# A change to a kernel

A Trainium2 kernel in raw Bass. Each change is traced through the code before it is run; then its result is given, and at the end why.

## The inputs

From the reference program:

~~~python
kernel_name = 'mk_recurrent_d1_jaxref_r8_e1f749'
~~~

The reference program's inputs, by name, type and shape:

~~~text
L0_attn_hidden_states: float32 [4, 256, 512]
L0_attn_in_proj_w: float32 [18560, 512]
L0_attn_conv_w: float32 [10240, 1, 4]
L0_attn_conv_b: float32 [10240]
L0_attn_dt_bias: float32 [128]
L0_attn_D: float32 [128]
L0_attn_norm_w: float32 [8192]
L0_attn_out_proj_w: float32 [512, 8192]
L0_ffn_gate_w: float32 [16, 512]
L0_ffn_u: float32 [896, 512]
L0_ffn_g: float32 [896, 512]
L0_ffn_d: float32 [512, 896]
~~~

## The kernel

This version passes the check below. Parts that the changes do not touch are left out, as marked.

~~~python
from contextlib import ExitStack
import numpy as np
import concourse.bass as bass
from concourse import mybir
ALU = mybir.AluOpType
ACT = mybir.ActivationFunctionType
F32 = mybir.dt.float32
F32R = mybir.dt.float32r
U32 = mybir.dt.uint32
P = 128
T = 1024
H = 512
KT = H // P
NH, HD = 128, 64
G = 8
GH = NH // G
NTT = T // P
NX = 10
NGP = 8
NOP = 8
GROUP_PIECES = NX + NGP + NOP
NE, FI = 16, 56
NF = NE * FI // P
NCP = NX * 5
EPS = 1e-5
STG = 4
WXS = 3
PHASE1 = [[("x", 0, m) for m in range(3, NX)], [("x", 1, m) for m in range(3, NX)]]
GATE_PIECES = [("g", 0, i) for i in range(NGP)]
OUT_PIECES = [("o", 0, i) for i in range(NOP)]
SEQ = []
for _i, _x in enumerate(PHASE1[0]):
    SEQ += [_x, GATE_PIECES[_i]]
SEQ += [GATE_PIECES[7]]
SEQ += OUT_PIECES + [("x", 1, m) for m in range(3)]
SEQ += PHASE1[1]
SEQ += [("x", 2, m) for m in range(3)]
POS = {p: i for i, p in enumerate(SEQ)}
NPIECE = len(SEQ)
assert NPIECE % STG == 0
DTV = 4 + 2 * G
INIT = 12
AHEAD = 3
C_ID, C_TRI, C_NGT, C_A, C_IOTA, C_RC, CW = 0, 128, 512, 640, 768, 784, 784 + 1024
def constants():
    c = np.zeros((P, CW), np.float32)
    i = np.arange(P)
    le = (i[:, None] <= i[None, :]).astype(np.float32)
    c[:, C_ID:C_ID + P] = np.eye(P)
    c[:, C_TRI:C_TRI + 3 * P] = np.concatenate([le, np.ones((P, P)), le], 1)
    c[:, C_NGT:C_NGT + P] = -(i[:, None] > i[None, :]).astype(np.float32)
    c[:, C_A:C_A + NH] = -(np.arange(NH) + 1)
    c[:, C_IOTA:C_IOTA + NE] = np.arange(NE)
    rc = np.zeros((P, 2, 4, P), np.float32)
    for part in range(2):
        for h in range(4):
            rc[2 + 4 * part + h, :, h, :] = -1.0
    c[:, C_RC:C_RC + 1024] = rc.reshape(P, 1024)
    return c
def selector():
    return (np.arange(NE)[:, None] == np.arange(NE * FI)[None, :] // FI).astype(np.float32)
def build(nc, hid, wstream, wdt, cparams, nweight, dtb, dvec, rw, consts, sel, out):
    with ExitStack() as ctx:
        def sb(name, shape, dt=F32):
            return ctx.enter_context(nc.sbuf_tensor(name, shape, dt))
        def psum(name, shape):
            return ctx.enter_context(nc.psum_tensor(name, shape, F32))
        def sem(name):
            return ctx.enter_context(nc.semaphore(name))
        cs_rows = nc.dram_tensor("cs_rows", [2, NTT, NH, P], F32).ap()
        cs_cols = nc.dram_tensor("cs_cols", [4, 2, NH, 3, P], F32).ap()
        dt_scr = nc.dram_tensor("dt_scr", [P, G, 2, P], F32).ap()
        xT_hi = sb("xT_hi", [P, KT, T], F32R)
        xT_lo = sb("xT_lo", [P, KT, T], F32R)
        stg = sb("stg", [P, STG, H])
        wx_hi = sb("wx_hi", [P, WXS, KT, P], F32R)
        wx_lo = sb("wx_lo", [P, WXS, KT, P], F32R)
        wg_hi = sb("wg_hi", [P, 2, KT, H], F32R)
        wg_lo = sb("wg_lo", [P, 2, KT, H], F32R)
        wo_hi = sb("wo_hi", [P, NOP, H], F32R)
        wo_lo = sb("wo_lo", [P, NOP, H], F32R)
        acc = sb("acc", [P, NTT, H])
        xdt = sb("xdt", [P, 4, GH * HD])
        bc = sb("bc", [P, 2, H])
        gm = sb("gm", [P, 2, 3, P])
        decay = sb("decay", [P, 2, 3, 4, P])
        rowt = [sb(f"rowt{i}", [NE, 2, 4, P], F32R) for i in range(2)]
        colt = [sb(f"colt{i}", [10, 3, P], F32R) for i in range(2)]
        conv = sb("conv", [P, 3, H])
        th = sb("th", [P, 2, H])
        xc = sb("xc", [P, 2, H])
        yg = sb("yg", [P, 2, 2, GH * HD])
        yT_hi = sb("yT_hi", [P, NOP, P], F32R)
        yT_lo = sb("yT_lo", [P, NOP, P], F32R)
        cst = sb("cst", [P, C_A])
        dtg = sb("dtg", [P, 2, NTT, GH])
        cpar = sb("cpar", [P, NCP])
        cps = sb("cps", [P, NX, 5])
        nwt = sb("nwt", [P, NOP])
        junk = sb("junk", [P, H], mybir.dt.bfloat16)
        ssq = sb("ssq", [P, 2, 2, 2])
        msq = sb("msq", [P, 2, 2])
        rstd = sb("rstd", [P, 2, 2])
        mhalf = sb("mhalf", [P, NTT])
        st6 = sb("st6", [P, NTT, 6])
        mv2 = sb("mv2", [P, NTT, 2])
        ident_b = sb("ident_b", [P, P], mybir.dt.bfloat16)
        mask_b = sb("mask_b", [P, P], mybir.dt.bfloat16)
        ident = cst[:, C_ID:C_ID + P]
        tri3 = cst[:, C_TRI:C_TRI + 3 * P]
        ngt = cst[:, C_NGT:C_NGT + P]
        pj = [psum(f"pj{i}", [P, H]) for i in range(2)]
        seg = psum("seg", [P, 3, H])
        xbank = [pj[0][:, :], pj[1][:, :], seg[:, 2, :]]
        gbank = [pj[1][:, :], pj[0][:, :]]
        yb = psum("yb", [P, H])
        tb = psum("tb", [P, H])
        ob = psum("ob", [P, H])
        fbank = [[pj[0][:, :], pj[1][:, :]], [seg[:, 0, :], seg[:, 1, :]]]
        tbank = [tb[:, :], yb[:, :], ob[:, :]]
        names = """consts tail pw xn_st xn_v xn_p xn xn_T xT_hi xT_lo wdt_hi wdt_lo pdt dt_raw dt_T z sp_a sp_e sp_l dtv dt_scr cs_p
            cs_hi cs_lo scr init hi lo cpar cps nw dtload pj tap conv tanh silu xt xdt bc_prod gm
            segs exp w y xD u sg yg sq ms rstd yT yhi ylo o acc frl rt_q rt_c rt_p rt_e rt_d rt_x rt_s rt_T
            rt_hi rt_lo selr fp fth fa fhi flo fo fot fr outs xre""".split()
        S = {n: sem("s_" + n) for n in names}
        s_load = [sem(f"s_load{i}") for i in range(STG)]
        s_hid = [sem(f"s_hid{i}") for i in range(NTT)]
        s_rc = [sem(f"s_rc{i}") for i in range(2)]
        def grown(g, half, per, k):
            return g * (2 * per) + (half * per + k)
        def at(g, half, per, k):
            return grown(g, half, per, k) + 1
        def pieces_until(g, p):
            if p[0] == "x" and p[1] == 0 and p[2] < AHEAD:
                return g * NPIECE + (p[2] + 1)
            return g * NPIECE + (AHEAD + POS[p] + 1)
        def piece_source(g, p):
            kind, half, i = p
            if kind == "x":
                return (g + half // 2) * GROUP_PIECES + i
            return g * GROUP_PIECES + (i + (NX if kind == "g" else NX + NGP))
        def piece_dest(p, hi_lo):
            kind, _, i = p
            if kind == "x":
                return (wx_hi, wx_lo)[hi_lo][:, i % WXS].rearrange("p k c -> p (k c)")
            if kind == "g":
                return (wg_hi, wg_lo)[hi_lo][:, i // KT, i % KT, :]
            return (wo_hi, wo_lo)[hi_lo][:, i, :]
        FFN0 = G * GROUP_PIECES
        K0 = AHEAD + G * NPIECE - AHEAD
        FSEQ = [("x", 0, i) for i in range(2 * NF)] + [("o", 0, i) for i in range(NF)] \
            + [("x", 1, i) for i in range(2 * NF)]
        FPOS = {p: i for i, p in enumerate(FSEQ)}
        def f32(ap):
            return ap.bitcast(F32)
        block = ctx.enter_context(nc.Block())
        dA = decay[:, 0].rearrange("p b h l -> p (b h l)")[:, 0:NTT * NH].rearrange("p (t h) -> p t h", t=NTT)
        dtall = xdt[:, 0]
        tmp1 = xdt[:, 1]
        tmp2 = xdt[:, 2]
        ygf = yg[:, :, :, :].rearrange("p a b c -> p (a b c)")
        drg = ygf[:, 0:2 * G * P].rearrange("p (g a x) -> p g a x", g=G, a=2)
        wdt_raw = ygf[:, 2048:2048 + H]
        dtb_t = ygf[:, 2560:2560 + NH]
        d_t = gm[:, 0, 0, :]
        extra = ygf[:, 2816:2816 + (C_RC - C_A)]
        rcr = conv[0:10, 0:2].rearrange("p a b -> p (a b)")
        cs_hi_t = wg_hi[:, 0].rearrange("p k c -> p (k c)")[:, 0:12 * P].rearrange("p (t l) -> p t l", t=12)
        cs_lo_t = wg_lo[:, 0].rearrange("p k c -> p (k c)")[:, 0:12 * P].rearrange("p (t l) -> p t l", t=12)
        hT_hi = wg_hi[:, :, :, :].rearrange("p a k c -> p (a k) c")
        hT_lo = wg_lo[:, :, :, :].rearrange("p a k c -> p (a k) c")
        wT_hi = yT_hi[0:NE].rearrange("p a b -> p (a b)")
        wT_lo = yT_lo[0:NE].rearrange("p a b -> p (a b)")
        selraw = decay[0:NE, 0].rearrange("p b h l -> p (b h l)")[:, 0:NE * FI]
        rw_raw = bc[:, 0, 0:KT * NE]
        rt = gm[:, :, :, :].rearrange("p a b c -> p (a b c)")
        le = rt[:, 0:128].rearrange("p (t e) -> p t e", t=NTT)
        mx8 = rt[:, 128:192].rearrange("p (t e) -> p t e", t=NTT)
        ix8 = rt[:, 192:256].rearrange("p (t e) -> p t e", t=NTT)
        ixf = rt[:, 256:320].rearrange("p (t e) -> p t e", t=NTT)
        den = rt[:, 320:328]
        rden = rt[:, 328:336]
        w2 = rt[:, 336:352].rearrange("p (t e) -> p t e", t=NTT)
        wr = rt[:, 352:480].rearrange("p (t e) -> p t e", t=NTT)
        iota = rt[:, 496:512]
        rwh = wg_hi[:, 1, 3, 0:KT * NE].rearrange("p (k e) -> p k e", k=KT)
        rwl = wg_lo[:, 1, 3, 0:KT * NE].rearrange("p (k e) -> p k e", k=KT)
        wr1 = rt[:, 512:640].rearrange("p (t e) -> p t e", t=NTT)
        sel_all = rowt[0][:, :, :, :].rearrange("k c h l -> k (c h l)")
        @block.sync
        def _(sp):
            for i in range(NTT):
                nc.sync.dma_start(acc[:, i, :], hid[i * P:(i + 1) * P, :]).then_inc(s_hid[i], 16)
                if i == 0:
                    nc.sync.dma_start(cst[:, :], consts[:, 0:C_A]).then_inc(S["consts"], 16)
# ... lines 196 to 210 left out
            sp.wait_ge(S["scr"], 8 * 16)
            sp.wait_ge(S["init"], INIT)
            def load_piece(g, p):
                k = AHEAD + POS[p]
                sp.wait_ge(S["lo"], g * NPIECE + max(k - STG + 1, 1))
                nc.sync.dma_start(stg[:, k % STG, :],
                                  wstream[bass.ds(piece_source(g, p), 1)].rearrange("o p c -> (o p) c")
                                  ).then_inc(s_load[k % STG], 16)
            def load_exponents(g, half, n):
                b, q = n // 4, n % 4
                bb = 2 * half + b
                sp.wait_ge(S["segs"], at(g, half, 8, max(n - 1, 0)))
                h0 = g * GH + 4 * q
                nc.sync.dma_start(f32(rowt[n % 2][0:2]), cs_rows[:, 2 * bb:2 * bb + 2, bass.ds(h0, 4), :]
                                  ).then_inc(s_rc[n % 2], 16)
                for part in range(2):
                    nc.sync.dma_start(f32(colt[n % 2][2 + 4 * part:6 + 4 * part]),
                                      cs_cols[bb, part, bass.ds(h0, 4), :, :]).then_inc(s_rc[n % 2], 16)
            with nc.sync.Fori(0, G) as g:
                for half in range(2):
# ... lines 231 to 233 left out
                    for p in SEQ[lo:hi]:
                        load_piece(g, p)
                        if half == 0 and p == SEQ[3]:
                            sp.wait_ge(S["dt_scr"], 16)
                            sp.wait_ge(S["xD"], at(g, 0, 8, 0))
                            nc.sync.dma_start(dtg[:, :, :, :].rearrange("p a t h -> p (a t h)"),
                                              dt_scr[:, bass.ds(g, 1)].rearrange("p o a x -> p (o a x)")
                                              ).then_inc(S["dtload"], 16)
                    if half == 0:
                        sp.wait_ge(S["ylo"], at(g, 0, 8, 4))
                        nc.sync.dma_start(nwt[:, :], nweight[bass.ds(g, 1)].rearrange("o p c -> (o p) c")
                                          ).then_inc(S["nw"], 16)
# ... lines 246 to 257 left out
            sp.wait_ge(S["y"], at(G, 0, 8, 0))
            nc.sync.dma_start(rw_raw, rw).then_inc(S["frl"], 16)
            nc.sync.dma_start(selraw, sel).then_inc(S["frl"], 16)
            nc.sync.dma_start(iota, consts[:, C_IOTA:C_IOTA + NE]).then_inc(S["frl"], 16)
            sp.wait_ge(S["xD"], at(G, 0, 8, 0))
            for i in range(NTT):
                nc.sync.dma_start(xdt[:, i // 2, (i % 2) * H:(i % 2 + 1) * H], hid[i * P:(i + 1) * P, :]
# ... lines 265 to 270 left out
            for i in range(NTT):
                sp.wait_ge(S["fr"], 3 * (i + 1))
                nc.sync.dma_start(out[i * P:(i + 1) * P, :], acc[:, i, :]).then_inc(S["outs"], 16)
            sp.wait_ge(S["outs"], 16 * NTT)
        @block.tensor
        def _(pe):
            for name in "pj xt bc_prod segs y yT o".split():
                nc.tensor.sem_inc(S[name], 1)
            def product(dst, hi_w, lo_w, hi_x, lo_x, first, last):
                nc.tensor.matmul(dst, hi_w, hi_x, start=first, stop=False)
                nc.tensor.matmul(dst, hi_w, lo_x, start=False, stop=False)
                return nc.tensor.matmul(dst, lo_w, hi_x, start=False, stop=last)
# ... lines 283 to 313 left out
            pe.wait_ge(S["cs_lo"], 3)
            pe.wait_ge(S["init"], INIT)
            def x_chunk(g, half, m):
                pe.wait_ge(S["lo"], pieces_until(g, ("x", half, m)))
                if m < 2:
                    pe.wait_ge(S["sg"], at(g, half, 8, 0))
                elif m == 2:
                    pe.wait_ge(S["exp"], at(g, half, 8, 0))
                else:
                    pe.wait_ge(S["conv"], at(g, half, 3 * NX, 3 * (m - 2)))
# ... lines 324 to 328 left out
            def x_turn(g, half, j):
                pe.wait_ge(S["silu"], at(g, half, NX, j + 3))
                if j == 0:
                    pe.wait_ge(S["u"], at(g, half, 8, 0))
                else:
                    pe.wait_ge(S["xdt"], at(g, half, 8, j))
                for t in range(4):
                    mm = nc.tensor.transpose(yb[:, t * P:(t + 1) * P], xc[:, j % 2, t * P:(t + 1) * P], ident)
                mm.then_inc(S["xt"], 1)
            def bc_products(g, half):
                pe.wait_ge(S["silu"], at(g, half, NX, 2))
                pe.wait_ge(S["exp"], at(g, half, 8, 0))
                for b in range(2):
                    t0 = 2 * b * P
                    nc.tensor.matmul(seg[:, b, 0:2 * P], bc[:, 0, t0:t0 + P], bc[:, 1, t0:t0 + 2 * P],
                                     start=True, stop=True)
                    mm = nc.tensor.matmul(seg[:, b, 2 * P:3 * P], bc[:, 0, t0 + P:t0 + 2 * P],
                                          bc[:, 1, t0 + P:t0 + 2 * P], start=True, stop=True)
                mm.then_inc(S["bc_prod"], 1)
            def exponents(g, half, n):
                if n == 0:
                    pe.wait_ge(S["gm"], at(g, half, 2, 2))
                    pe.wait_ge(S["conv"], at(g, half, 3 * NX, 27))
                pe.wait_ge(S["exp"], at(g, half, 8, n))
                pe.wait_ge(s_rc[n % 2], grown(g, half, 4 * 48, 48 * (n // 2 + 1)))
                for blk in range(3):
                    masked = blk != 1
                    mm = nc.tensor.matmul(seg[:, blk, :], colt[n % 2][:, blk, :],
                                          rowt[n % 2][0:10, min(blk, 1)].rearrange("k h l -> k (h l)"),
                                          start=True, stop=not masked)
                    if masked:
                        mm = nc.tensor.matmul(seg[:, blk, :].rearrange("p (h l) -> p h l", h=4), ident_b[:, :],
                                              mask_b[:, :].unsqueeze(1).to_broadcast([P, 4, P]),
                                              start=False, stop=True)
                mm.then_inc(S["segs"], 1)
            def gate_chunk(g, half, n):
                o, t = (n // 2) % 2, 4 * half + 2 * (n // 4) + n % 2
                if half == 0 and n in (0, 2):
                    pe.wait_ge(S["lo"], pieces_until(g, ("g", 0, 4 * o + 3)))
                if n < 2:
                    pe.wait_ge(S["conv"], at(g, half, 3 * NX, 3 * (8, 10)[n]))
                else:
                    pe.wait_ge(S["sg"], at(g, half, 8, n - 1))
                for k in range(KT):
                    mm = product(gbank[n % 2], xT_hi[:, k, t * P:(t + 1) * P], xT_lo[:, k, t * P:(t + 1) * P],
                                 wg_hi[:, o, k, :], wg_lo[:, o, k, :], k == 0, k == KT - 1)
                mm.then_inc(S["pj"], 1)
            def scan(g, half, n):
                b, q = n // 4, n % 4
                pe.wait_ge(S["w"], at(g, half, 8, n + 1))
                if n == 0:
                    pe.wait_ge(S["xdt"], at(g, half, 8, 8))
                else:
                    pe.wait_ge(S["u"], at(g, half, 8, n))
                for h in range(4):
                    cols = slice((4 * q + h) * HD, (4 * q + h + 1) * HD)
                    o0, o1 = slice(h * HD, (h + 1) * HD), slice(256 + h * HD, 256 + (h + 1) * HD)
                    nc.tensor.matmul(yb[:, o0], decay[:, n % 2, 0, h, :], xdt[:, 2 * b, cols], start=True, stop=True)
                    nc.tensor.matmul(yb[:, o1], decay[:, n % 2, 1, h, :], xdt[:, 2 * b, cols], start=True, stop=False)
                    mm = nc.tensor.matmul(yb[:, o1], decay[:, n % 2, 2, h, :], xdt[:, 2 * b + 1, cols],
                                          start=False, stop=True)
                mm.then_inc(S["y"], 1)
            def y_turn(g, half, b, done, c, r):
                if r == 0 and c == 0:
                    pe.wait_ge(S["yg"], at(g, half, 8, 4 if done else 0))
                pe.wait_ge(S["ylo"], at(g, half, 8, done + 2 * c + r))
                for i in range(4):
                    col = (4 * r + i) * P
                    mm = nc.tensor.transpose(tb[:, i * P:(i + 1) * P], yg[:, b, c, col:col + P], ident)
                mm.then_inc(S["yT"], 1)
            def out_proj(g, half, done, c, ks=range(NOP)):
                if ks[0] == 0:
                    pe.wait_ge(S["ylo"], at(g, half, 8, done + 2 * c + 2))
                    pe.wait_ge(S["acc"], at(g, half, 4, done // 2 + c))
                    if half == 0 and done:
                        pe.wait_ge(S["lo"], pieces_until(g, ("o", 0, 7)))
                for k in ks:
                    mm = product(ob[:, :], yT_hi[:, k, :], yT_lo[:, k, :], wo_hi[:, k, :], wo_lo[:, k, :],
                                 k == 0, k == NOP - 1)
                if ks[-1] == NOP - 1:
                    mm.then_inc(S["o"], 1)
# ... lines 410 to 443 left out
            pe.wait_ge(S["rt_lo"], 1)
            pe.wait_ge(S["exp"], at(G, 0, 8, 0))
            for i in range(2):
                tok = slice(i * H, (i + 1) * H)
                for k in range(KT):
                    mm = product(seg[0:NE, i, :], rwh[:, k, :], rwl[:, k, :], xT_hi[:, k, tok], xT_lo[:, k, tok],
                                 k == 0, k == KT - 1)
                mm.then_inc(S["rt_q"], 1)
            def experts_in(half, f, part):
                i = 2 * f + part
# ... lines 454 to 456 left out
                if e == 0:
                    pe.wait_ge(S["sg"], at(G, 0, 8, 0))
                if e >= 2:
                    pe.wait_ge(S["fa"], 3 * (e - 2) + 1 + part)
# ... lines 461 to 464 left out
            for c in range(2):
                y_turn(G, 0, 1, 0, c, 0)
                if c == 0:
                    pe.wait_ge(S["rt_c"], 2)
                    pe.wait_ge(S["u"], at(G, 0, 8, 0))
                    for i in range(NTT):
                        mm = nc.tensor.transpose(yb[:, i * NE:(i + 1) * NE],
                                                 xc[0:NE, i // 4, (i % 4) * P:(i % 4 + 1) * P], ident[0:NE, 0:NE])
                    mm.then_inc(S["rt_p"], 1)
                    experts_in(0, 0, 0)
                y_turn(G, 0, 1, 0, c, 1)
# ... lines 476 to 478 left out
            def expert_weights():
                pe.wait_ge(S["rt_s"], 1)
                pe.wait_ge(S["exp"], at(G, 0, 8, 0))
                for i in range(NTT):
                    mm = nc.tensor.transpose(seg[0:NE, i // 4, (i % 4) * P:(i % 4 + 1) * P], wr[:, i, :], ident)
                mm.then_inc(S["rt_T"], 1)
                pe.wait_ge(S["rt_hi"], 2)
                pe.wait_ge(S["rt_lo"], 2)
                pe.wait_ge(S["selr"], 1)
            for half in range(2):
# ... lines 489 to 500 left out
                pe.wait_ge(S["flo"], NF * (half + 1))
                pe.wait_ge(S["acc"], at(G, 0, 4, 2))
                if half == 0:
                    pe.wait_ge(S["lo"], K0 + FPOS[("o", 0, NF - 1)] + 1)
# ... lines 505 to 513 left out
        def _(act):
# ... lines 515 to 531 left out
            act.wait_ge(S["sp_a"], 1)
            nc.scalar.activation(tmp2, tmp1, ACT.Exp, scale=-1.0).then_inc(S["sp_e"], 1)
            act.wait_ge(S["sp_e"], 1)
            nc.scalar.activation(tmp1, tmp2, ACT.Ln, bias=1.0).then_inc(S["sp_l"], 1)
# ... lines 536 to 540 left out
            def split_hi(g, p, need_pj=None, need_o=None):
                k = AHEAD + POS[p]
                act.wait_ge(s_load[k % STG], g * (16 * NPIECE // STG) + 16 * (k // STG + 1))
                if need_pj is not None:
                    act.wait_ge(S["pj"], need_pj)
                if need_o is not None:
                    act.wait_ge(S["o"], need_o)
                nc.scalar.activation(piece_dest(p, 0), stg[:, k % STG, :], ACT.Copy).then_inc(S["hi"], 1)
            act.wait_ge(S["dtv"], DTV)
            nc.scalar.dma_start(dt_scr, drg).then_inc(S["dt_scr"], 16)
            act.wait_ge(S["init"], INIT)
            act.wait_ge(S["cs_hi"], 3)
            act.wait_ge(S["scr"], 8 * 16)
            def tap(g, half, m):
                act.wait_ge(S["pj"], at(g, half, 18, m + 1))
                act.wait_ge(S["silu"], at(g, half, NX, max(m - 2, 0)))
                if half == 0 and m == 0:
                    act.wait_ge(S["cps"], g + 1)
                nc.scalar.activation(conv[:, m % 3, :], xbank[m % 3], ACT.Identity,
                                     bias=cps[:, m, 4:5], scale=cps[:, m, 3:4]).then_inc(S["tap"], 1)
            def x_tanh(g, half, m):
                act.wait_ge(S["conv"], at(g, half, 3 * NX, 3 * (m + 1)))
                if m < 2:
                    act.wait_ge(S["yg"], at(g, half, 8, 0))
                else:
                    act.wait_ge(S["silu"], at(g, half, NX, m - 1))
                nc.scalar.activation(th[:, m % 2, :], conv[:, m % 3, :], ACT.Tanh).then_inc(S["tanh"], 1)
            def gate_tanh(g, half, n):
                act.wait_ge(S["pj"], at(g, half, 18, NX + n + 1))
                if n < 2:
                    act.wait_ge(S["silu"], at(g, half, NX, 9 + n))
                else:
                    act.wait_ge(S["yg"], at(g, half, 8, n - 1))
                nc.scalar.activation(th[:, n % 2, :], gbank[n % 2], ACT.Tanh, scale=0.5).then_inc(S["tanh"], 1)
            def decays(g, half, n):
                act.wait_ge(S["segs"], at(g, half, 8, n + 1))
                act.wait_ge(S["y"], at(g, half, 8, max(n - 1, 0)))
                nc.scalar.activation(decay[:, n % 2].rearrange("p b h l -> p (b h l)"),
                                     seg[:, :, :].rearrange("p b c -> p (b c)"), ACT.Exp).then_inc(S["exp"], 1)
            def square(g, half, n):
                b, o, c = n // 4, (n // 2) % 2, n % 2
                act.wait_ge(S["yg"], at(g, half, 8, n + 1))
                act.wait_ge(S["ms"], at(g, half, 4, 2 if b else 0))
                act.wait_ge(S["sq"], at(g, half, 8, n))
                nc.scalar.activation(junk[:, :], yg[:, b, c, o * H:(o + 1) * H], ACT.Square,
                                     accum_out=ssq[:, b, c, o:o + 1]).then_inc(S["sq"], 1)
            def y_hi(g, half, done, c, r):
                act.wait_ge(S["yT"], at(g, half, 8, done + 2 * c + r + 1))
                act.wait_ge(S["o"], at(g, half, 4, done // 2 + c))
                if half == 0 and done == 4:
                    act.wait_ge(S["nw"], 16 * g + 16)
                for i in range(4):
                    k = 4 * r + i
                    ins = nc.scalar.activation(yT_hi[:, k, :], tb[:, i * P:(i + 1) * P], ACT.Copy,
                                               scale=nwt[:, k:k + 1])
                ins.then_inc(S["yhi"], 1)
            with nc.scalar.Fori(0, G) as g:
                for half in range(2):
# ... lines 599 to 634 left out
                    square(g, half, 7)
            act.wait_ge(S["frl"], 48)
            act.wait_ge(S["sg"], at(G, 0, 8, 0))
            nc.scalar.activation(rwh.rearrange("p k e -> p (k e)"), rw_raw, ACT.Copy).then_inc(S["rt_hi"], 1)
            act.wait_ge(S["xt"], at(G, 0, 8, 0))
            for i in range(2):
                act.wait_ge(S["rt_q"], i + 1)
                nc.scalar.activation(xc[0:NE, i, :], seg[0:NE, i, :], ACT.Copy).then_inc(S["rt_c"], 1)
            y_hi(G, 0, 0, 0, 0)
            y_hi(G, 0, 0, 0, 1)
            act.wait_ge(S["rt_d"], 1)
            nc.scalar.activation(le, le, ACT.Exp).then_inc(S["rt_e"], 1)
            y_hi(G, 0, 0, 1, 0)
            y_hi(G, 0, 0, 1, 1)
            def ffn_split(kind, half, j):
                k = K0 + FPOS[(kind, half, j)]
                act.wait_ge(s_load[k % STG], 16 * (k // STG + 1))
                if kind == "x" and (half or j >= WXS):
                    prev = 2 * NF * half + j - WXS if j >= WXS else 2 * NF - 1
                    act.wait_ge(S["fp"], 3 * (prev // 2) + prev % 2 + 1)
                nc.scalar.activation(piece_dest((kind, 0, j), 0), stg[:, k % STG, :], ACT.Copy).then_inc(S["hi"], 1)
            act.wait_ge(S["yg"], at(G, 0, 8, 0))
            for half in range(2):
                for f in range(NF):
                    e = half * NF + f
                    act.wait_ge(S["fp"], 3 * e + 1)
                    if e >= 1:
                        act.wait_ge(S["fa"], 3 * e)
                    nc.scalar.activation(th[:, 0, :], fbank[e % 2][0], ACT.Tanh, scale=0.5).then_inc(S["fth"], 1)
                    if e == 0:
                        act.wait_ge(S["rt_T"], 1)
                        act.wait_ge(S["o"], at(G, 0, 4, 2))
                        nc.scalar.activation(wT_hi[:, :], seg[0:NE, 0:2, :].rearrange("p b c -> p (b c)"), ACT.Copy
# ... lines 668 to 689 left out
        def _(pool):
# ... lines 691 to 698 left out
            def split_lo(k_value, p, k):
                pool.wait_ge(S["hi"], k_value)
                nc.gpsimd.tensor_tensor(piece_dest(p, 1), stg[:, k % STG, :], f32(piece_dest(p, 0)),
                                        ALU.subtract).then_inc(S["lo"], 1)
            nc.gpsimd.memset(f32(wo_hi[:, 1:, :]), 0.0).then_inc(S["init"], 1)
            nc.gpsimd.memset(f32(wo_lo[:, 1:, :]), 0.0).then_inc(S["init"], 1)
            pool.wait_ge(S["xn_T"], NTT)
            nc.gpsimd.memset(acc[:, :, :], 0.0).then_inc(S["init"], 1)
            for k in range(AHEAD):
                split_lo(k + 1, ("x", 0, k), k)
            pool.wait_ge(S["dtv"], 3)
            pool.wait_ge(S["wdt_lo"], 1)
            nc.gpsimd.memset(yg[:, 1, :, :], 0.0).then_inc(S["init"], 1)
            pool.wait_ge(S["init"], INIT)
            def d_term(g, half, b, o):
                pool.wait_ge(S["xdt"], at(g, half, 8, 8))
                pool.wait_ge(S["yT"], at(g, half, 8, 4 if b else 0))
                pool.wait_ge(S["sq"], at(g, half, 8, 0))
                for c in range(2):
                    src = xdt[:, 2 * b + c, o * H:(o + 1) * H].rearrange("p (h d) -> p h d", d=HD)
                    r = dtg[:, 1, 4 * half + 2 * b + c, 8 * o:8 * o + 8].unsqueeze(2).to_broadcast([P, 8, HD])
                    nc.gpsimd.tensor_tensor(yg[:, b, c, o * H:(o + 1) * H].rearrange("p (h d) -> p h d", d=HD),
                                            src, r, ALU.mult).then_inc(S["xD"], 1)
            def inverse_rms(g, half, b):
                first = b == 1
                pool.wait_ge(S["ms"], at(g, half, 4, 2 if first else 4))
                pool.wait_ge(S["acc"], at(g, half, 4, 0))
                nc.gpsimd.tensor_tensor(rstd[:, b, :], msq[:, b, :], mhalf[:, 0:2], ALU.pow
                                        ).then_inc(S["rstd"], 1)
            with nc.gpsimd.Fori(0, G) as g:
                for half in range(2):
# ... lines 730 to 756 left out
        def _(dve):
            for name in "conv silu xdt gm w u sg yg ms ylo acc".split():
                nc.vector.sem_inc(S[name], 1)
            nc.vector.memset(ssq[:, :, :, :], 0.0).then_inc(S["init"], 1)
            nc.vector.memset(nwt[:, :], 1.0).then_inc(S["init"], 1)
            def tile_stats(i):
                dve.wait_ge(s_hid[i], 16)
                nc.vector.bn_stats(st6[:, i, :], acc[:, i, :]).then_inc(S["xn_st"], 1)
                dve.wait_ge(S["xn_st"], 2 * i + 1)
                nc.vector.bn_aggr(mv2[:, i, :], st6[:, i, :]).then_inc(S["xn_st"], 1)
                dve.wait_ge(S["xn_st"], 2 * i + 2)
                nc.vector.tensor_scalar(mv2[:, i, 1:2], mv2[:, i, 1:2], EPS, None, ALU.add).then_inc(S["xn_v"], 1)
            def tile_normalize(i):
                dve.wait_ge(S["xn_p"], i + 2)
                nc.vector.tensor_scalar(acc[:, i, :], acc[:, i, :], mv2[:, i, 0:1], mv2[:, i, 1:2],
                                        ALU.subtract, ALU.mult).then_inc(S["xn"], 1)
            def tile_lo(i):
                dve.wait_ge(S["xT_hi"], i + 1)
                sl = slice(i * P, (i + 1) * P)
                nc.vector.tensor_tensor(xT_lo[:, :, sl], tbank[i % 3].rearrange("p (k t) -> p k t", k=KT),
                                        f32(xT_hi[:, :, sl]), ALU.subtract).then_inc(S["xT_lo"], 1)
            for i in range(NTT + 3):
                if i < NTT:
                    tile_stats(i)
                if 1 <= i <= NTT:
                    tile_normalize(i - 1)
                if i >= 3:
                    tile_lo(i - 3)
            dve.wait_ge(S["wdt_hi"], 1)
            nc.vector.tensor_tensor(wo_lo[:, 0, :], wdt_raw, f32(wo_hi[:, 0, :]), ALU.subtract
                                    ).then_inc(S["wdt_lo"], 1)
            dve.wait_ge(S["consts"], 16)
            nc.vector.tensor_copy(ident_b[:, :], ident).then_inc(S["init"], 1)
            nc.vector.tensor_scalar(mask_b[:, :], tri3[:, 0:P], 1e9, -1e9, ALU.mult, ALU.add).then_inc(S["init"], 1)
            dve.wait_ge(S["tail"], 64)
            for i in range(2):
                nc.vector.tensor_copy(rowt[i][0:10].rearrange("k c h l -> k (c h l)"), rcr).then_inc(S["init"], 1)
                nc.vector.tensor_scalar(colt[i][:, :, :].rearrange("k c l -> k (c l)"), rcr[:, 0:3 * P], 0.0, 1.0,
                                        ALU.mult, ALU.add).then_inc(S["init"], 1)
            for i in range(2):
                dve.wait_ge(S["dt_T"], i + 1)
                nc.vector.tensor_tensor(dtall[:, 512 * i:512 * i + 512].rearrange("p (t h) -> p t h", t=4),
                                        seg[:, i, :].rearrange("p (t h) -> p t h", t=4),
                                        dtb_t.unsqueeze(1).to_broadcast([P, 4, NH]), ALU.add).then_inc(S["z"], 1)
            dve.wait_ge(S["sp_l"], 1)
            dve.wait_ge(S["z"], 2)
            nc.vector.scalar_tensor_tensor(out=tmp2, in0=dtall, scalar=0.0, in1=tmp1, op0=ALU.max, op1=ALU.add
                                           ).then_inc(S["dtv"], 1)
            dve.wait_ge(S["dtv"], 1)
            nc.vector.tensor_scalar(tmp1, tmp2, 0.001, 100.0, ALU.max, ALU.min).then_inc(S["dtv"], 1)
            dve.wait_ge(S["dtv"], 2)
            nc.vector.tensor_tensor(dA, tmp1.rearrange("p (t h) -> p t h", t=NTT),
# ... lines 809 to 816 left out
            for gi in range(G):
# ... lines 818 to 820 left out
                nc.vector.tensor_tensor(drg[:, gi, 1, :].rearrange("p (t h) -> p t h", t=NTT),
                                        tmp2.rearrange("p (t h) -> p t h", t=NTT)[:, :, hs],
                                        d_t[:, hs].unsqueeze(1).to_broadcast([P, NTT, GH]),
                                        ALU.mult).then_inc(S["dtv"], 1)
            def conv_taps(g, half, m):
                x = xbank[m % 3].rearrange("p (b t) -> p b t", b=2)
                y = conv[:, m % 3, :].rearrange("p (b t) -> p b t", b=2)
                dve.wait_ge(S["tap"], at(g, half, NX, m + 1))
                for s in (1, 2, 3):
                    if s > 1:
                        dve.wait_ge(S["conv"], at(g, half, 3 * NX, 3 * m + s - 1))
                    nc.vector.scalar_tensor_tensor(out=y[:, :, s:], in0=x[:, :, 0:256 - s],
                                                   scalar=cps[:, m, 3 - s:4 - s], in1=y[:, :, s:],
                                                   op0=ALU.mult, op1=ALU.add).then_inc(S["conv"], 1)
            def x_silu(g, half, m):
                dve.wait_ge(S["tanh"], at(g, half, 18, m + 1))
                dve.wait_ge(S["conv"], at(g, half, 3 * NX, 3 * m + 3))
                if m < 2:
                    dst = bc[:, m, :]
                    dve.wait_ge(S["bc_prod"], at(g, half, 1, 0))
                else:
                    dst = xc[:, m % 2, :]
                    dve.wait_ge(S["xt"], at(g, half, 8, max(m - 3, 0)))
                nc.vector.scalar_tensor_tensor(out=dst, in0=th[:, m % 2, :], scalar=1.0, in1=conv[:, m % 3, :],
                                               op0=ALU.add, op1=ALU.mult).then_inc(S["silu"], 1)
            def x_times_dt(g, half, j):
                dve.wait_ge(S["xt"], at(g, half, 8, j + 1))
                if j == 0:
                    if half == 0:
                        dve.wait_ge(S["dtload"], 16 * g + 16)
                    dve.wait_ge(S["y"], at(g, half, 8, 0))
                    dve.wait_ge(S["xD"], at(g, half, 8, 0))
                dt = dtg[:, 0, 4 * half:4 * half + 4, 2 * j:2 * j + 2].unsqueeze(3).to_broadcast([P, 4, 2, HD])
                nc.vector.tensor_tensor(xdt[:, :, j * P:(j + 1) * P].rearrange("p t (h d) -> p t h d", h=2),
                                        yb[:, :].rearrange("p (t h d) -> p t h d", t=4, h=2), dt, ALU.mult
                                        ).then_inc(S["xdt"], 1)
            def mask_products(g, half, b):
                dve.wait_ge(S["bc_prod"], at(g, half, 1, 1))
                dve.wait_ge(S["w"], at(g, half, 8, 0))
                nc.vector.tensor_tensor(gm[:, b].rearrange("p k l -> p (k l)"), seg[:, b, 0:3 * P], tri3, ALU.mult
                                        ).then_inc(S["gm"], 1)
            def block_weights(g, half, n):
                dve.wait_ge(S["exp"], at(g, half, 8, n + 1))
                if n == 0:
                    dve.wait_ge(S["gm"], at(g, half, 2, 2))
                d = decay[:, n % 2]
                nc.vector.tensor_tensor(d, d, gm[:, n // 4].unsqueeze(2).to_broadcast([P, 3, 4, P]), ALU.mult
                                        ).then_inc(S["w"], 1)
            def gate_silu(g, half, n):
                dve.wait_ge(S["tanh"], at(g, half, 18, NX + n + 1))
                nc.vector.scalar_tensor_tensor(out=th[:, n % 2, :], in0=th[:, n % 2, :], scalar=1.0,
                                               in1=gbank[n % 2], op0=ALU.add, op1=ALU.mult
                                               ).then_inc(S["sg"], 1)
            def add_scan(g, half, n):
                b, q = n // 4, n % 4
                dve.wait_ge(S["y"], at(g, half, 8, n + 1))
                dve.wait_ge(S["xD"], at(g, half, 8, 4 * b + 2 * (q // 2) + 2))
                dst = yg[:, b, :, q * 256:(q + 1) * 256]
                nc.vector.tensor_tensor(dst, yb[:, :].rearrange("p (c x) -> p c x", c=2), dst, ALU.add
                                        ).then_inc(S["u"], 1)
            def apply_gate(g, half, n):
                b, o, c = n // 4, (n // 2) % 2, n % 2
                dve.wait_ge(S["u"], at(g, half, 8, (n // 2) * 2 + 2))
                dve.wait_ge(S["sg"], at(g, half, 8, n + 1))
                dst = yg[:, b, c, o * H:(o + 1) * H]
                nc.vector.tensor_tensor(dst, dst, th[:, n % 2, :], ALU.mult).then_inc(S["yg"], 1)
            def mean_square(g, half, b):
                k = 0 if b == 1 else 2
                dve.wait_ge(S["sq"], at(g, half, 8, 0 if b == 1 else 4))
                dve.wait_ge(S["rstd"], at(g, half, 2, 0))
                nc.vector.tensor_tensor(msq[:, b, :], ssq[:, b, :, 0], ssq[:, b, :, 1], ALU.add).then_inc(S["ms"], 1)
                dve.wait_ge(S["ms"], at(g, half, 4, k + 1))
                nc.vector.tensor_scalar(msq[:, b, :], msq[:, b, :], 1.0 / (GH * HD), 4.0 * EPS, ALU.mult, ALU.add
                                        ).then_inc(S["ms"], 1)
            def y_lo(g, half, done, c, r):
                dve.wait_ge(S["yhi"], at(g, half, 8, done + 2 * c + r + 1))
                for i in range(4):
                    k = 4 * r + i
                    ins = nc.vector.scalar_tensor_tensor(out=yT_lo[:, k, :], in0=tb[:, i * P:(i + 1) * P],
                                                         scalar=nwt[:, k:k + 1], in1=f32(yT_hi[:, k, :]),
                                                         op0=ALU.mult, op1=ALU.subtract)
                ins.then_inc(S["ylo"], 1)
            def add_output(g, half, done, c):
                b = 0 if done else 1
                tile = 4 * half + c if done else (6 if half == 0 else 2) + c
                dve.wait_ge(S["o"], at(g, half, 4, done // 2 + c + 1))
                dve.wait_ge(S["rstd"], at(g, half, 2, 2 if done else 1))
                nc.vector.scalar_tensor_tensor(out=acc[:, tile, :], in0=ob[:, :], scalar=rstd[:, b, c:c + 1],
                                               in1=acc[:, tile, :], op0=ALU.mult, op1=ALU.add
                                               ).then_inc(S["acc"], 1)
            with nc.vector.Fori(0, G) as g:
                for half in range(2):
                    if half == 0:
                        dve.wait_ge(S["cpar"], 16 * g + 16)
                        dve.wait_ge(S["tap"], at(g, 0, NX, 0))
                        nc.vector.tensor_scalar(cps[:, :, :].rearrange("p m k -> p (m k)"), cpar[:, :], 0.5, None,
                                                ALU.mult).then_inc(S["cps"], 1)
                        dve.wait_ge(S["cps"], g + 1)
                    for m in range(NX):
# ... lines 920 to 962 left out
            def step(ins):
                steps[0] += 1
                ins.then_inc(S["rt_x"], 1)
                dve.wait_ge(S["rt_x"], steps[0])
            dve.wait_ge(S["frl"], 48)
            nc.vector.tensor_copy(sel_all[:, 0:NE * FI], selraw).then_inc(S["selr"], 1)
            y_lo(G, 0, 0, 0, 0)
            y_lo(G, 0, 0, 0, 1)
            logits = yb[:, 0:NTT * NE].rearrange("p (t e) -> p t e", t=NTT)
            dve.wait_ge(S["rt_p"], 1)
            for i in range(NTT):
                step(nc.vector.max(mx8[:, i, :], logits[:, i, :]))
# ... lines 975 to 991 left out
            nc.vector.tensor_tensor(wr, wr, wr1, ALU.add).then_inc(S["rt_s"], 1)
# ... lines 993 to 1027 left out
def kernel(**inputs):
# ... lines 1029 to 1032 left out
    def contraction_tiles(w):
        return w.T.reshape(KT, P, -1).transpose(1, 0, 2).reshape(P, -1)
# ... lines 1035 to 1069 left out
    args = [nc.dram_tensor(k, v.shape, mybir.dt.from_np(v.dtype), kind="ExternalInput").ap()
            for k, v in arrays.items()]
    out = nc.dram_tensor("out", (T, H), F32, kind="ExternalOutput").ap()
# ... lines 1073 to 1076 left out
~~~

## The check

Each version is built for the chip and then run in the instruction-level simulator with its race detector on. The run must end, and the outputs must be finite and agree with the reference within bounds. A version can fail by a data race, a semaphore race, a deadlock, NaN or inf, wrong values, a read of memory that it has not written, or a refusal by the build. The simulator fills memory that was never written with NaN and refuses most reads of bytes that still belong to an earlier tile. The race detector takes semaphore waits and drains, with what follows from them, as order. Queue order serves between TensorE's matmuls and transposes, except in the row-tile case below; on another engine it does not order a compute instruction's write after an earlier compute instruction's read, whatever the distance. It also counts as data races, when nothing orders them, two engines on one PSUM bank and 32-partition quadrant, reads included; two matmuls from different row tiles of one tiling mode into one bank and quadrant; and two Pool instructions in which different Q7 cores both read or both write the same 16 partitions, the cores being counted from each operand's start partition. A wait on an engine's compute instruction covers its earlier compute instructions. Most reads of SBUF or PSUM bytes last written under another tensor's name are refused, padding included.

## Change 1, to the kernel above

~~~diff
--- before.py
+++ after.py
@@ -39,7 +39,7 @@
 NPIECE = len(SEQ)
 assert NPIECE % STG == 0
 DTV = 4 + 2 * G
-INIT = 12
+INIT = 10
 AHEAD = 3
 C_ID, C_TRI, C_NGT, C_A, C_IOTA, C_RC, CW = 0, 128, 512, 640, 768, 784, 784 + 1024
 def constants():
@@ -83,7 +83,7 @@
         xdt = sb("xdt", [P, 4, GH * HD])
         bc = sb("bc", [P, 2, H])
         gm = sb("gm", [P, 2, 3, P])
-        decay = sb("decay", [P, 2, 3, 4, P])
+        decay = sb("decay", [P, 2, 4, 3, P])
         rowt = [sb(f"rowt{i}", [NE, 2, 4, P], F32R) for i in range(2)]
         colt = [sb(f"colt{i}", [10, 3, P], F32R) for i in range(2)]
         conv = sb("conv", [P, 3, H])
@@ -104,8 +104,6 @@
         mhalf = sb("mhalf", [P, NTT])
         st6 = sb("st6", [P, NTT, 6])
         mv2 = sb("mv2", [P, NTT, 2])
-        ident_b = sb("ident_b", [P, P], mybir.dt.bfloat16)
-        mask_b = sb("mask_b", [P, P], mybir.dt.bfloat16)
         ident = cst[:, C_ID:C_ID + P]
         tri3 = cst[:, C_TRI:C_TRI + 3 * P]
         ngt = cst[:, C_NGT:C_NGT + P]
@@ -154,7 +152,7 @@
         def f32(ap):
             return ap.bitcast(F32)
         block = ctx.enter_context(nc.Block())
-        dA = decay[:, 0].rearrange("p b h l -> p (b h l)")[:, 0:NTT * NH].rearrange("p (t h) -> p t h", t=NTT)
+        dA = decay[:, 0].rearrange("p h b l -> p (h b l)")[:, 0:NTT * NH].rearrange("p (t h) -> p t h", t=NTT)
         dtall = xdt[:, 0]
         tmp1 = xdt[:, 1]
         tmp2 = xdt[:, 2]
@@ -171,7 +169,7 @@
         hT_lo = wg_lo[:, :, :, :].rearrange("p a k c -> p (a k) c")
         wT_hi = yT_hi[0:NE].rearrange("p a b -> p (a b)")
         wT_lo = yT_lo[0:NE].rearrange("p a b -> p (a b)")
-        selraw = decay[0:NE, 0].rearrange("p b h l -> p (b h l)")[:, 0:NE * FI]
+        selraw = decay[0:NE, 0].rearrange("p h b l -> p (h b l)")[:, 0:NE * FI]
         rw_raw = bc[:, 0, 0:KT * NE]
         rt = gm[:, :, :, :].rearrange("p a b c -> p (a b c)")
         le = rt[:, 0:128].rearrange("p (t e) -> p t e", t=NTT)
@@ -352,14 +350,9 @@
                 pe.wait_ge(S["exp"], at(g, half, 8, n))
                 pe.wait_ge(s_rc[n % 2], grown(g, half, 4 * 48, 48 * (n // 2 + 1)))
                 for blk in range(3):
-                    masked = blk != 1
                     mm = nc.tensor.matmul(seg[:, blk, :], colt[n % 2][:, blk, :],
                                           rowt[n % 2][0:10, min(blk, 1)].rearrange("k h l -> k (h l)"),
-                                          start=True, stop=not masked)
-                    if masked:
-                        mm = nc.tensor.matmul(seg[:, blk, :].rearrange("p (h l) -> p h l", h=4), ident_b[:, :],
-                                              mask_b[:, :].unsqueeze(1).to_broadcast([P, 4, P]),
-                                              start=False, stop=True)
+                                          start=True, stop=True)
                 mm.then_inc(S["segs"], 1)
             def gate_chunk(g, half, n):
                 o, t = (n // 2) % 2, 4 * half + 2 * (n // 4) + n % 2
@@ -383,9 +376,9 @@
                 for h in range(4):
                     cols = slice((4 * q + h) * HD, (4 * q + h + 1) * HD)
                     o0, o1 = slice(h * HD, (h + 1) * HD), slice(256 + h * HD, 256 + (h + 1) * HD)
-                    nc.tensor.matmul(yb[:, o0], decay[:, n % 2, 0, h, :], xdt[:, 2 * b, cols], start=True, stop=True)
-                    nc.tensor.matmul(yb[:, o1], decay[:, n % 2, 1, h, :], xdt[:, 2 * b, cols], start=True, stop=False)
-                    mm = nc.tensor.matmul(yb[:, o1], decay[:, n % 2, 2, h, :], xdt[:, 2 * b + 1, cols],
+                    nc.tensor.matmul(yb[:, o0], decay[:, n % 2, h, 0, :], xdt[:, 2 * b, cols], start=True, stop=True)
+                    nc.tensor.matmul(yb[:, o1], decay[:, n % 2, h, 1, :], xdt[:, 2 * b, cols], start=True, stop=False)
+                    mm = nc.tensor.matmul(yb[:, o1], decay[:, n % 2, h, 2, :], xdt[:, 2 * b + 1, cols],
                                           start=False, stop=True)
                 mm.then_inc(S["y"], 1)
             def y_turn(g, half, b, done, c, r):
@@ -575,8 +568,8 @@
             def decays(g, half, n):
                 act.wait_ge(S["segs"], at(g, half, 8, n + 1))
                 act.wait_ge(S["y"], at(g, half, 8, max(n - 1, 0)))
-                nc.scalar.activation(decay[:, n % 2].rearrange("p b h l -> p (b h l)"),
-                                     seg[:, :, :].rearrange("p b c -> p (b c)"), ACT.Exp).then_inc(S["exp"], 1)
+                nc.scalar.activation(decay[:, n % 2].rearrange("p h b l -> p b h l"),
+                                     seg[:, :, :].rearrange("p b (h l) -> p b h l", h=4), ACT.Exp).then_inc(S["exp"], 1)
             def square(g, half, n):
                 b, o, c = n // 4, (n // 2) % 2, n % 2
                 act.wait_ge(S["yg"], at(g, half, 8, n + 1))
@@ -786,8 +779,6 @@
             nc.vector.tensor_tensor(wo_lo[:, 0, :], wdt_raw, f32(wo_hi[:, 0, :]), ALU.subtract
                                     ).then_inc(S["wdt_lo"], 1)
             dve.wait_ge(S["consts"], 16)
-            nc.vector.tensor_copy(ident_b[:, :], ident).then_inc(S["init"], 1)
-            nc.vector.tensor_scalar(mask_b[:, :], tri3[:, 0:P], 1e9, -1e9, ALU.mult, ALU.add).then_inc(S["init"], 1)
             dve.wait_ge(S["tail"], 64)
             for i in range(2):
                 nc.vector.tensor_copy(rowt[i][0:10].rearrange("k c h l -> k (c h l)"), rcr).then_inc(S["init"], 1)
@@ -864,8 +855,10 @@
                 if n == 0:
                     dve.wait_ge(S["gm"], at(g, half, 2, 2))
                 d = decay[:, n % 2]
-                nc.vector.tensor_tensor(d, d, gm[:, n // 4].unsqueeze(2).to_broadcast([P, 3, 4, P]), ALU.mult
-                                        ).then_inc(S["w"], 1)
+                d = d.rearrange("p h b l -> p h (b l)")
+                nc.vector.scalar_tensor_tensor(out=d, in0=d, scalar=1.0,
+                                               in1=gm[:, n // 4].rearrange("p b l -> p (b l)").unsqueeze(1).to_broadcast([P, 4, 3 * P]),
+                                               op0=ALU.min, op1=ALU.mult).then_inc(S["w"], 1)
             def gate_silu(g, half, n):
                 dve.wait_ge(S["tanh"], at(g, half, 18, NX + n + 1))
                 nc.vector.scalar_tensor_tensor(out=th[:, n % 2, :], in0=th[:, n % 2, :], scalar=1.0,
~~~

### Trace

1. The hunks, in order.
 - `INIT = 10`: the threshold of every `S["init"]` wait falls by two.
 - `decay` becomes `[P, 2, 4, 3, P]`: same bytes, head before block.
 - `ident_b` and `mask_b` lose their SBUF tensors.
 - `dA` and `selraw` are flattened through the new axis names.
 - `exponents`: the two mask matmuls per call go, and all three remaining ones have `start=True, stop=True` into `seg` banks 0..2.
 - `scan`: indices become `decay[:, n % 2, h, blk, :]`.
 - `decays`: a four-dimension permuted write and a four-dimension read of `seg`.
 - DVE prologue: two `init` increments go, with the writes of `ident_b` and `mask_b`.
 - `block_weights`: `tensor_tensor` becomes `scalar_tensor_tensor` with `ALU.min` by 1.0, then a multiply by `gm`.

2. The `init` count. Do ten increments remain, and can anything hang at 10?
 - GpSimd prints four: `wo_hi`, `wo_lo`, `acc`, `yg[:, 1]`.
 - DVE prints `ssq` and `nwt`, then the `for i in range(2)` loop gives 2 × (rowt + colt) = 4.
 - That is 4 + 2 + 4 = 10, and with the removed pair 12, which is the old constant.
 - The waits at INIT on sync, PE, ACT and Pool therefore still need every remaining increment, so no partial set can meet them. No hang and no early pass arises here.

3. Does a wait go missing with the removed DVE pair? `dve.wait_ge(S["consts"], 16)` stays, and it is what orders the later DVE reads of `tri3` in `mask_products`. `rcr` reads follow `dve.wait_ge(S["tail"], 64)`, also kept. The PE reads of `ident_b` and `mask_b` are removed with their writers, so no printed reader is left.

4. The layout, with numbers. One buffer of `decay` is 4·3·128 = 1536 fp32 per partition.
 - Element (h, b, l) lies at h·384 + b·128 + l.
 - `decays` views it as `"p h b l -> p b h l"`: steps b 128, h 384, l 1, counts 3, 4, 128.
 - The source is `seg` as `p b (h l)` with h=4: steps b 512, h 128, l 1, the same counts in the same order. So bank b, columns h·128+l goes to (h, b, l).
 - No rearrange merges nonadjacent axes, since the permuted view is left in four dimensions; dim 0 is the partition on both sides.
 - Elements run over [0, 1536) exactly once, all written. Start is aligned, and the output is in SBUF, so the PSUM write rule has no part.

5. `scan` reads `decay[:, n % 2, h, 0, :]`, `[h, 1]`, `[h, 2]`, each 128 contiguous elements at h·384, +128, +256. For h = 3 the last is 1152+256 = 1408..1535, inside the buffer. These are blocks 0, 1 and 2 of head h, the same operands as before under the new order. Accumulation in `yb[:, o1]` keeps its start/stop pair, and the intermediate matmuls are unchanged.

6. `dA` takes the first NTT·NH = 1024 of 1536 elements, and `selraw` the first 16·56 = 896. Both are flat prefixes of a buffer whose flat size did not change, so writer and reader use the same bytes. Their ordering lines did not change.

7. PSUM after the mask matmuls go. Banks 0, 1, 2 of `seg` each get one matmul with `start=True`, which overwrites. `mm.then_inc(S["segs"], 1)` stays on the last of the three; the Trainium skill's TensorE page says matmuls complete in program order, so this increment covers banks 0 and 1. `decays` waits for `segs` at n+1, and the next `exponents` waits for `exp` at n, so read and overwrite alternate. Trip n=0, n=4 and n=7 have the same pairing.

8. What value now stands above the diagonal? Formerly `mask_b` added -1e9 where `tri3` is zero, since `tri3*1e9 - 1e9` is 0 or -1e9, so `Exp` gave 0. Now blocks 0 and 2 hold the bare difference, which is positive for s > l.
 - A is `-(np.arange(NH) + 1)`, down to -128, and dt lies in [0.001, 100].
 - For head 128 and dt about 0.1 across 127 tokens the difference is near 128·0.1·127 ≈ 1600, far beyond 88. `Exp` then gives +Inf in `decay`.
 - Smaller dt could avoid it, but at the floor 0.001 only. An infinite intermediate is thus likely.

9. Does that Inf reach a product? `op0=ALU.min` with 1.0 comes first: min(Inf, 1) = 1. Then `op1=ALU.mult` by `gm`, which `mask_products` made as `seg * tri3`, gives 1·0 = 0 where tri3 is zero. No Inf·0 takes place, because the min precedes the multiply. NaN would need a NaN or infinite exponent, and the matmul operands are finite sums of `cs` parts.

10. Does the cap alter valid entries? For l ≥ s the difference is a sum of nonpositive terms, so exp ≤ 1 up to rounding. Block 1 (source in the first tile, target in the second) is likewise nonpositive. The cap touches only rounding above 1 near the diagonal.

11. Operands of the new DVE instruction. `d` is `[P, 4, 384]`; `gm[:, n // 4]` is `[P, 3, 128]`, merged to `[P, 384]`, then `[P, 1, 384]`, broadcast to `[P, 4, 384]`. Index b·128+l agrees on both sides. All are fp32 in SBUF starting at partition 0, so both inputs share a quadrant, and the hang rule of the VectorE page does not arise. The output equals in0 element for element, so the in-place form reads each element before its write; a two-source op has no two-port mode. Three dimensions fit.

12. Order of that instruction. It waits for `exp` at n+1 and, for n = 0, `gm` at 2; `scan` waits for `w` at n+1 before its read. `decays` at n waits for `y` at max(n-1, 0), so buffer n % 2 is free of `scan` n-2. At n = 2 that is y of n=0 and n=1's predecessor, the same count as the old buffer scheme needs. ACT's overwrite of DVE's bytes follows through `w` → `y`.

13. What remains is the Inf written by ACT into `decay`. The check demands finite outputs, and the Inf is consumed by min in the single reader before `scan`. If the simulator itself objects to a non-finite intermediate, this is where it would stop; the printed lines do not settle that.

14. Forecast. Layout, counts, shapes and order all close. The riskiest new access is the read of a possibly infinite `decay` in `block_weights`, closed by `op0=ALU.min, op1=ALU.mult`. A pass is expected, with an Inf met on the way as the one serious alternative.

Verdict before the run: it passes the check (chance of passing: 60 in 100).

### Result

The version produced NaN or inf.

~~~text
NonfiniteError: dt.float32@seg_set:[[1536, 128], [1, 1536]]_acted has 43557 nonfinite elements, 22.15423583984375%
~~~

## Trying a fix

Step 8 predicts the overflow, and step 13 marks the simulator's objection. The message reports `seg` after ACT's `Exp`: 43557 of 128·1536 = 196608 elements. Blocks 0 and 2 have 2·4·8128 = 65024 unmasked positions. The cap must precede `Exp`; `ALU.min` comes afterwards.

~~~diff
--- before.py
+++ after.py
@@ -119,5 +119,5 @@
         names = """consts tail pw xn_st xn_v xn_p xn xn_T xT_hi xT_lo wdt_hi wdt_lo pdt dt_raw dt_T z sp_a sp_e sp_l dtv dt_scr cs_p
             cs_hi cs_lo scr init hi lo cpar cps nw dtload pj tap conv tanh silu xt xdt bc_prod gm
-            segs exp w y xD u sg yg sq ms rstd yT yhi ylo o acc frl rt_q rt_c rt_p rt_e rt_d rt_x rt_s rt_T
+            segs cap exp w y xD u sg yg sq ms rstd yT yhi ylo o acc frl rt_q rt_c rt_p rt_e rt_d rt_x rt_s rt_T
             rt_hi rt_lo selr fp fth fa fhi flo fo fot fr outs xre""".split()
         S = {n: sem("s_" + n) for n in names}
@@ -570,5 +570,9 @@
                 act.wait_ge(S["y"], at(g, half, 8, max(n - 1, 0)))
                 nc.scalar.activation(decay[:, n % 2].rearrange("p h b l -> p b h l"),
-                                     seg[:, :, :].rearrange("p b (h l) -> p b h l", h=4), ACT.Exp).then_inc(S["exp"], 1)
+                                     seg[:, :, :].rearrange("p b (h l) -> p b h l", h=4), ACT.Relu, scale=-1.0
+                                     ).then_inc(S["cap"], 1)
+                act.wait_ge(S["cap"], grown(g, half, 8, n + 1))
+                d = decay[:, n % 2].rearrange("p h b l -> p (h b l)")
+                nc.scalar.activation(d, d, ACT.Exp, scale=-1.0).then_inc(S["exp"], 1)
             def square(g, half, n):
                 b, o, c = n // 4, (n // 2) % 2, n % 2
~~~

`Relu` of the negated difference, then `Exp` with scale -1, gives exp(min(x, 0)), so nothing exceeds 1 and `gm` still zeroes the masked places. Both passes stay on ACT, so no new cross-engine wait can deadlock. `cap` starts at zero and gains eight per half, matching `grown`; its wait orders the in-place `Exp`. The remaining risk is a count upset by a left-out call, or a later fault in `block_weights`; both look small. Chance of passing: 87 in 100.

The patched version passed the check.

The pass confirms that capping before `Exp` removes the nonfinite values; the patched version was not run on a chip. It cures the fault at its source. The message does not itself name `Exp`; that follows from `decays`. The price is a second ACT pass with a wait inside `decays`, and `ALU.min` in `block_weights` is left with at most rounding to cap. That `cap` gains eight per half assumes left-out calls.

## Why change 1 failed

The check lists "NaN or inf" without limiting it to the outputs, so a value that a later instruction would remove still fails where an activation writes it. Before the change, `mask_b` added -1e9 ahead of `ACT.Exp`, which kept these entries at 0. On a chip the result would likely have been right, since min(Inf, 1)·0 = 0 follows from the code; this was not run.

The trace in hindsight. Step 8 found the Inf and the reason for it. Step 13 named the right place but left the point open: "If the simulator itself objects to a non-finite intermediate, this is where it would stop; the printed lines do not settle that." The check lists "NaN or inf" apart from "wrong values", so this should have weighed more. Step 14 was wrong to call the risk closed by `op0=ALU.min, op1=ALU.mult` and to expect a pass. Step 9 showed only that the Inf does not reach the product, not that none is written.

Step 8 also misstates a bound: "at the floor 0.001 only". For head 128 over 127 tokens, overflow needs an average dt above about 88/(128·127) = 0.0054, so dt up to about five times the floor stays finite in that head. The other heads, whose A is smaller in magnitude, need more. The conclusion that Inf was likely still held.

Steps 2 and 4 to 7 on count, layout and PSUM order hold, and the patched version keeps those parts of the change.

To carry over. When a change moves a mask or a cap from before an `Exp` to after it, check whether the unmasked exponent can overflow, because the check faults the Inf where the activation writes it, even if a later min would remove it.
